# A change to a kernel

A Trainium2 kernel in raw Bass. Each change is traced through the code before it is run; then its result is given, and at the end why.

## The inputs

The reference program's inputs, by name, type and shape:

~~~text
x: float32 [8, 128, 256]
ctx_2048: float32 [8, 128, 256]
mask_BxS2_bk0: bool [8, 128]
mask_BxS2_ik0: int32 [8, 128]
g_xattn: float32 [2]
g_ffn: float32 [2]
L0_ffn_w1: float32 [1024, 256]
L0_ffn_w2: float32 [1024, 256]
L0_ffn_w3: float32 [256, 1024]
L1_xattn_Wq: float32 [256, 256]
L1_xattn_bq: float32 [256]
L1_xattn_Wk: float32 [256, 256]
L1_xattn_bk: float32 [256]
L1_xattn_Wv: float32 [256, 256]
L1_xattn_bv: float32 [256]
L1_xattn_Wo: float32 [256, 256]
L1_xattn_bo: float32 [256]
L1_xattn_ln_gamma: float32 [256]
L1_xattn_ln_beta: float32 [256]
L1_xattn_residual_scale: float32 []
L1_ffn_w_gate: float32 [1024, 256]
L1_ffn_w_up: float32 [1024, 256]
L1_ffn_w_down: float32 [256, 1024]
~~~

## The kernel

This version passes the check below. Parts that the changes do not touch are left out, as marked.

~~~python
import math
from contextlib import ExitStack
import concourse.bass as bass
from concourse import mybir
P = 128
NT = 8
D = 256
DC = D // P
FF = 1024
FC = FF // P
HALF = FF // 2
GS = 64
NH = 16
HD = D // NH
HB32 = 32
CT4 = P // HB32
HPC = P // HD
TG = 512
NG = NT * P // TG
TPG = TG // P
QB = 127.0
Q_EPS = 1e-5
LN_EPS = 1e-5
NEG = 1e30
MAGIC = 1.5 * 2.0 ** 23
CLIP = 50.0
EXP_HI = math.exp(CLIP)
EXP_LO = math.exp(-CLIP)
RES_MAX = 0.3
F32 = mybir.dt.float32
F32R = mybir.dt.float32r
U8 = mybir.dt.uint8
I32 = mybir.dt.int32
ALU = mybir.AluOpType
ACT = mybir.ActivationFunctionType
AX = mybir.AxisListType
def live(u):
    return 0 <= u < NT
def need(eng, sem, value):
    if value > 0:
        eng.wait_ge(sem, value)
def pipeline(step, lag=1):
    for t in range(NT + lag):
        step(t, t % 2)
def gated_block(nc, x, ctx, ctx_t, mask_b, mask_i, scalars, w0_in, w3_0, wqkvo, bq, bk, bv, bo,
                gamma, beta, w1_in, wd_1, ident_in, heads_in, out):
    with ExitStack() as stack:
        def sb(name, shape, dt=F32):
            return stack.enter_context(nc.sbuf_tensor(name, shape, dt))
        def sem(name):
            return stack.enter_context(nc.semaphore(name))
        X = sb("X", [P, NT, D])
        CTX = sb("CTX", [P, NT, D])
        CTXT = sb("CTXT", [P, DC, NT * P])
        MASK8 = sb("MASK8", [P, NT, P], U8)
        MASKS = sb("MASKS", [P, 2, NT, P])
        MASKF = MASKS[:, 0, :, :]
        MASKB = MASKS[:, 1, :, :]
        MASKI = sb("MASKI", [P, NT], I32)
        SC_HI = sb("SC_HI", [P, NT])
        GATES = sb("GATES", [P, 5])
        TANHG = sb("TANHG", [P, 4])
        VG = sb("VG", [P, NT])
        ident = sb("ident", [P, P])
        HM = sb("HM", [P, HPC])
        ONES = sb("ONES", [P, P])
        WARM = sb("WARM", [P, 1])
        MHALF = sb("MHALF", [P, 1])
        WRAW = sb("WRAW", [P, 3, DC * FF])
        SGN = sb("SGN", [P, 3, DC * FF], F32R)
        ABSP = sb("ABSP", [P, 3 * NT])
        ABSS = sb("ABSS", [P, 3])
        WSC = sb("WSC", [P, 3])
        WHI = sb("WHI", [P, 3, DC * FF], F32R)
        WLO = sb("WLO", [P, 3, DC * FF], F32R)
        WQK = sb("WQK", [P, 4, DC, D])
        BQ = sb("BQ", [P, DC])
        BK = sb("BK", [P, DC])
        BV = sb("BV", [P, D])
        BO = sb("BO", [P, D])
        GAM = sb("GAM", [P, D])
        BET = sb("BET", [P, D])
        RES = sb("RES", [P, 1])
        ST = sb("ST", [P, 2, 6])
        STA = sb("STA", [P, NT, 6])
        MVS = sb("MVS", [P, NT, 2])
        RSTD = sb("RSTD", [P, NT])
# ... lines 88 to 93 left out
        XH = sb("XH", [P, 2, D])
        HT = sb("HT", [P, 2, DC, P])
        SM = sb("SM", [P, 2, P])
        NMX = sb("NMX", [P, 2])
        EX = sb("EX", [P, 2, P])
        SUM = sb("SUM", [P, 2])
        RC = sb("RC", [P, 1])
        RR = sb("RR", [P, 1])
        ET = sb("ET", [P, 2, P])
        XSD = sb("XSD", [P, 2, 4])
        XR = sb("XR", [P, 4])
        XV = sb("XV", [P, D])
        XQ = sb("XQ", [P, 2, D])
        XQH = sb("XQH", [P, 2, DC, P], F32R)
        XQL = sb("XQL", [P, 2, DC, P], F32R)
        SIL = sb("SIL", [P, 2, HALF])
        HBQ = sb("HBQ", [P, 4, FF])
        HB = HBQ[:, 0:2, :]
        HSD = sb("HSD", [P, 2, FF // GS])
        HR = sb("HR", [P, 2, FF // GS])
        HQ = HBQ[:, 2:4, :]
        HQH = sb("HQH", [P, FC, P], F32R)
        HQL = sb("HQL", [P, FC, P], F32R)
        V1 = sb("V1", [P, 2, NH, HB32])
        SEL = sb("SEL", [P, 2 * CT4, HB32])
        SPREAD = sb("SPREAD", [P, 2 * DC, P])
        KTA = MASKS[:].rearrange("p a t n -> p (a t n)").rearrange("p (t c n) -> p t c n", t=NT,
                                                                    c=DC)
        VA = CTX
        PAR = sb("PAR", [P, 2])
        BQM = sb("BQM", [P, DC, 2])
        QM = sb("QM", [P, 2, DC, 2, P])
        PR = HBQ[:].rearrange("p (b a) n -> p b (a n)", b=2)
        RD = sb("RD", [P, P // 2])
        OT = sb("OT", [P, D])
        DL = sb("DL", [P, D])
        XD = sb("XD", [P, D])
        PV = sb("PV", [P, D])
        D1 = sb("D1", [P, D])
        D2 = sb("D2", [P, D])
        HTH = SGN[:, 0, :].rearrange("p (c n) -> p c n", c=DC)
        HTL = SGN[:, 1, :].rearrange("p (c n) -> p c n", c=DC)
        GUH = SGN[:, 2, 0:2 * TG].rearrange("p (b n) -> p b n", b=2)
        GUL = SGN[:, 2, 2 * TG:4 * TG].rearrange("p (b n) -> p b n", b=2)
        SG = WRAW[:, 2, 0:2 * TG].rearrange("p (b n) -> p b n", b=2)
        GU = WRAW[:, 2, 2 * TG:4 * TG].rearrange("p (b n) -> p b n", b=2)
        PB = [stack.enter_context(nc.psum_tensor(f"PB{i}", [P, 512], F32)) for i in range(8)]
        def sgn(m, c, a, b):
            return SGN[:, m, c * FF + a:c * FF + b]
        def sgn3(j):
            return SGN[:, 2, j * D:(j + 1) * D]
        def wcol(W, m, c, j):
            return W[:, m, c * FF + j * P:c * FF + (j + 1) * P]
        def wdown(W, j):
            return W[:, 2, j * D:(j + 1) * D]
        def down_bank(g, k):
            return PB[((4, 7), (5, 6))[g % 2][k // 2]][:, (k % 2) * D:(k % 2 + 1) * D]
        def flat(W):
            return W[:].rearrange("p m n -> p (m n)")
        def head_at(h):
            c, j, e = h // HPC, h % HPC // 2, h % 2
            return j * 4 * P + (2 * c + e) * P
        ld = {n: sem("ld_" + n) for n in ("x", "x2", "ctxt", "ctx", "mask", "small", "ident", "w0",
                                          "w3", "qk", "bias", "w1", "wd")}
        set_act, set_dve, set_pool = sem("set_act"), sem("set_dve"), sem("set_pool")
        set_a = sem("set_a")
# ... lines 160 to 165 left out
        x_done = sem("x_done")
        ln_done = sem("ln_done")
        xt_done = sem("xt_done")
        a_ht, a_sc, a_mk, a_mb, a_mx = (sem("a_" + n) for n in ("ht", "sc", "mk", "mb", "mx"))
        a_ex, a_te, a_et, a_ro, a_rc = (sem("a_" + n) for n in ("ex", "te", "et", "ro", "rc"))
        w_sgn, w_abs, w_abs1 = sem("w_sgn"), sem("w_abs"), sem("w_abs1")
        w_hi, w_lo = sem("w_hi"), sem("w_lo")
        wsum, wsc = sem("wsum"), sem("wsc")
        (b_xd, b_xq, b_xh, b_xl, b_gu, b_sil, b_h, b_am, b_sd, b_r, b_v, b_w, b_hq, b_ht, b_hh,
         b_hl, b_y) = (sem("b_" + n) for n in ("xd", "xq", "xh", "xl", "gu", "sil", "h", "am",
                                               "sd", "r", "v", "w", "hq", "ht", "hh", "hl", "y"))
# ... lines 177 to 188 left out
        def _(sp):
            for part, ts in (("x", slice(0, NT // 2)), ("x2", slice(NT // 2, NT))):
                sp.dma_start(X[:, ts, :], x.rearrange("t p d -> p t d")[:, ts, :]
                             ).then_inc(ld[part], 16)
            sp.dma_start(CTXT[:], ctx_t.rearrange("c p n -> p c n")).then_inc(ld["ctxt"], 16)
            sp.dma_start(CTX[:], ctx.rearrange("t p d -> p t d")).then_inc(ld["ctx"], 16)
            sp.dma_start(WRAW[:, 0:2, :].rearrange("p m (c n) -> p m c n", c=DC),
                         w0_in.rearrange("m c p n -> p m c n")).then_inc(ld["w0"], 16)
            sp.dma_start(WRAW[:, 2, :].rearrange("p (j n) -> p j n", j=FC),
                         w3_0.rearrange("j p n -> p j n")).then_inc(ld["w3"], 16)
            sp.dma_start(MASKI[:], mask_i).then_inc(ld["bias"], 16)
            for dst, src in ((BV[:], bv), (BO[:], bo), (GAM[:], gamma), (BET[:], beta)):
                sp.dma_start(dst, src.partition_broadcast(P)).then_inc(ld["bias"], 16)
            for dst, src in ((BQ[:], bq), (BK[:], bk), (HM[:], heads_in)):
                sp.dma_start(dst, src).then_inc(ld["bias"], 16)
            sp.dma_start(WQK[:], wqkvo.rearrange("m c p n -> p m c n")).then_inc(ld["qk"], 16)
            sp.wait_ge(w_sgn, NT)
            sp.wait_ge(w_abs, NT)
            sp.wait_ge(w_abs1, NT)
            sp.dma_start(WRAW[:, 0:2, :].rearrange("p m (c n) -> p m c n", c=DC),
                         w1_in.rearrange("m c p n -> p m c n")).then_inc(ld["w1"], 16)
            sp.dma_start(WRAW[:, 2, :].rearrange("p (j n) -> p j n", j=FC),
                         wd_1.rearrange("j p n -> p j n")).then_inc(ld["wd"], 16)
            o = out.rearrange("(i b) p d -> i p b d", b=2)
            for i in range(NT // 2):
                sp.wait_ge(x_done, 2 * i + 3 * NT + 2)
                sp.dma_start(o[i], X[:, 2 * i:2 * i + 2, :]).then_inc(stored, 16)
            sp.wait_ge(stored, 16 * NT // 2)
        @block.gpsimd
        def _(pool):
            nc.gpsimd.memset(MHALF[:], -0.5).then_inc(set_pool, 1)
            nc.gpsimd.memset(ONES[:], 1.0).then_inc(set_pool, 1)
            nc.gpsimd.memset(V1[:], 0.0).then_inc(set_pool, 1)
            nc.gpsimd.memset(SEL[:], 0.0).then_inc(set_pool, 1)
            pool.wait_ge(set_pool, 4)
            for r in range(2 * CT4):
                nc.gpsimd.memset(SEL[:, r, r:r + 1], 1.0).then_inc(set_pool, 1)
            nc.gpsimd.memset(SEL[:, 0, 2 * CT4:], 1.0).then_inc(set_pool, 1)
            def rstd(t, m):
                pool.wait_ge(ve_ready, m + 3)
                nc.gpsimd.tensor_tensor(RSTD[:, bass.ds(t, 1)], MVS[:, bass.ds(t, 1), 1],
                                        MHALF[:], ALU.pow).then_inc(rstd_ready, 1)
# ... lines 231 to 247 left out
            def halves(buf, p, half):
                return buf[:, p, half * HALF:(half + 1) * HALF].rearrange("p (g s) -> p g s",
                                                                          s=GS)
            def spread(buf, p, half):
                g = HALF // GS
                return buf[:, p, half * g:(half + 1) * g].unsqueeze(2).broadcast_to([P, g, GS])
            def scale_h(t, p, half):
                pool.wait_ge(b_r, 2 * t + half + 1)
                h = halves(HB, p, half)
                nc.gpsimd.tensor_tensor(h, h, spread(HR, p, half), ALU.mult).then_inc(b_v, 1)
            def quantised_h(t, p, half):
                need(pool, b_ht, 2 * t - 3 + half)
                pool.wait_ge(b_w, 4 * t + 2 * half + 2)
                nc.gpsimd.tensor_tensor(halves(HQ, p, half), halves(HB, p, half),
                                        spread(HSD, p, half), ALU.mult).then_inc(b_hq, 1)
            def w_lo_slice(t):
                pool.wait_ge(w_hi, t + 1)
                s = bass.ds(t * D, D)
                nc.gpsimd.tensor_tensor(WLO[:, :, s], WRAW[:, :, s],
                                        WHI[:, :, s].bitcast(F32), ALU.subtract
                                        ).then_inc(w_lo, 1)
            def step_b(t, p):
                if live(t - 1):
                    quantised_h(t - 1, 1 - p, 1)
                if live(t):
                    scale_h(t, p, 0)
                if live(t - 1):
                    w_lo_slice(t - 1)
                if live(t):
                    scale_h(t, p, 1)
                    quantised_h(t, p, 0)
                if live(t - 2):
                    rstd(t - 2, t - 2 + NT)
# ... lines 281 to 324 left out
        def _(dve):
            def stats_sum(t, p, m):
                dve.wait_ge(x_done, m + 1)
                nc.vector.bn_stats(ST[:, p, :], X[:, t, :]).then_inc(st_done, 1)
            def stats_mean(t, p, m):
                dve.wait_ge(st_done, m + 1)
                nc.vector.bn_aggr(MVS[:, t, :], ST[:, p, :]).then_inc(mv_ready, 1)
            def stats_eps(t, m):
                dve.wait_ge(mv_ready, m + 1)
                nc.vector.tensor_scalar(MVS[:, t, 1:2], MVS[:, t, 1:2], LN_EPS, None, ALU.add
                                        ).then_inc(ve_ready, 1)
            def stats(t, p, m):
                stats_sum(t, p, m)
                stats_mean(t, p, m)
                stats_eps(t, m)
            def norm(t, p, stage):
                n = t + stage * NT
                need(dve, xt_done, n - 1)
                if stage == 0:
                    dve.wait_ge(rstd_ready, 1 if t < NT // 2 else 2)
                else:
                    dve.wait_ge(rstd_ready, n - NT + 3)
                nc.vector.tensor_scalar(XH[:, p, :], X[:, t, :], MVS[:, bass.ds(t, 1), 0],
                                        RSTD[:, bass.ds(t, 1)], ALU.subtract, ALU.mult
                                        ).then_inc(ln_done, 1)
            for half in range(2):
                ts = range(half * NT // 2, (half + 1) * NT // 2)
                dve.wait_ge(ld[("x", "x2")[half]], 16)
                for t in ts:
                    nc.vector.bn_stats(STA[:, t, :], X[:, t, :]).then_inc(st_in, 1)
# ... lines 355 to 358 left out
                th = slice(ts[0], ts[-1] + 1)
                nc.vector.tensor_scalar(MVS[:, th, 1], MVS[:, th, 1], LN_EPS, None, ALU.add
                                        ).then_inc(ve_ready, 1)
            norm(0, 0, 0)
            norm(1, 1, 0)
            dve.wait_ge(ld["mask"], 16)
            nc.vector.tensor_copy(MASKF, MASK8[:]).then_inc(set_dve, 1)
            dve.wait_ge(set_dve, 1)
            nc.vector.tensor_scalar(MASKB, MASKF, -1.0, NEG, ALU.add, ALU.mult
                                    ).then_inc(set_dve, 1)
            nc.vector.tensor_reduce(VG[:], MASKF, AX.X, ALU.max).then_inc(set_dve, 1)
            dve.wait_ge(set_dve, 3)
            dve.wait_ge(set_act, 1)
            nc.vector.tensor_scalar(VG[:], VG[:], TANHG[:, 0:1], None, ALU.mult
                                    ).then_inc(set_a, 1)
            def step_a(t, p):
                if live(t):
                    dve.wait_ge(a_sc, t + 1)
                    need(dve, a_ex, t - 1)
                    nc.vector.scalar_tensor_tensor(
                        out=SM[:, p, :], in0=PB[2 + p][:, 0:P], scalar=1.0 / math.sqrt(D),
                        in1=MASKF[:, t, :], op0=ALU.mult, op1=ALU.mult).then_inc(a_mk, 1)
                if live(t - 1):
                    dve.wait_ge(a_ex, t)
                    nc.vector.reciprocal(RC[:], SUM[:, 1 - p:2 - p]).then_inc(a_rc, 1)
                if live(t):
                    dve.wait_ge(a_mk, t + 1)
                    nc.vector.tensor_tensor(SM[:, p, :], SM[:, p, :], MASKB[:, t, :], ALU.add
                                            ).then_inc(a_mb, 1)
                if live(t - 1):
                    dve.wait_ge(a_rc, 2 * t - 1)
                    nc.vector.tensor_tensor(RR[:], RC[:], VG[:, bass.ds(t - 1, 1)], ALU.mult
                                            ).then_inc(a_rc, 1)
                if live(t):
                    dve.wait_ge(a_mb, t + 1)
                    nc.vector.tensor_reduce(NMX[:, p:p + 1], SM[:, p, :], AX.X, ALU.max,
                                            negate=True).then_inc(a_mx, 1)
                if live(t + 2):
                    norm(t + 2, p, 0)
                if live(t - 1):
                    dve.wait_ge(a_rc, 2 * t)
                    dve.wait_ge(a_ro, t)
                    nc.vector.scalar_tensor_tensor(
                        out=X[:, t - 1, :], in0=PB[7 - p][:, 0:D], scalar=RR[:],
                        in1=X[:, t - 1, :], op0=ALU.mult, op1=ALU.add).then_inc(x_done, 1)
                if live(t - 2):
                    stats_mean(t - 2, p, t - 2)
                if live(t - 1):
                    stats_sum(t - 1, 1 - p, t - 1)
                if live(t - 2):
                    stats_eps(t - 2, t - 2)
                if t == 1:
                    dve.wait_ge(ld["w0"], 16)
                if live(t - 2):
                    nc.vector.tensor_reduce(ABSP[:, bass.ds(t - 2, 1)],
                                            WRAW[:, 0, bass.ds((t - 2) * D, D)], AX.X, ALU.add,
                                            apply_absolute_value=True).then_inc(w_abs1, 1)
            dve.wait_ge(set_a, 1)
            pipeline(step_a, lag=0)
            x_groups = [P, D // GS, GS]
            def x_view(buf):
                return buf.rearrange("p (g s) -> p g s", s=GS)
            def x_absmax(t, p):
                dve.wait_ge(ln_done, t + NT + 1)
                nc.vector.tensor_reduce(XSD[:, p, :], x_view(XH[:, p, :]), AX.X, ALU.max,
                                        apply_absolute_value=True).then_inc(b_xd, 1)
            def x_step(t, p):
                dve.wait_ge(b_xd, 5 * t + 1)
                nc.vector.tensor_scalar(XSD[:, p, :], XSD[:, p, :], Q_EPS, 1.0 / QB, ALU.max,
                                        ALU.mult).then_inc(b_xd, 1)
            def x_recip(t, p):
                dve.wait_ge(b_xd, 5 * t + 2)
                nc.vector.reciprocal(XR[:], XSD[:, p, :]).then_inc(b_xd, 1)
            def x_scale(t, p):
                dve.wait_ge(b_xd, 5 * t + 3)
                nc.vector.tensor_tensor(x_view(XV[:]), x_view(XH[:, p, :]),
                                        XR[:].unsqueeze(2).broadcast_to(x_groups), ALU.mult
                                        ).then_inc(b_xd, 1)
            def x_round(t, p):
                dve.wait_ge(b_xd, 5 * t + 4)
                nc.vector.tensor_scalar(XV[:], XV[:], MAGIC, -MAGIC, ALU.add, ALU.add
                                        ).then_inc(b_xd, 1)
            def x_quantised(t, p):
                dve.wait_ge(b_xd, 5 * t + 5)
                nc.vector.tensor_tensor(x_view(XQ[:, p, :]), x_view(XV[:]),
                                        XSD[:, p, :].unsqueeze(2).broadcast_to(x_groups),
                                        ALU.mult).then_inc(b_xq, 1)
            def quant_x(t, p):
                norm(t, p, 1)
                x_absmax(t, p)
                x_step(t, p)
                x_recip(t, p)
                x_scale(t, p)
                x_round(t, p)
                x_quantised(t, p)
# ... lines 454 to 463 left out
            def h_part(p, half):
                return HB[:, p, half * HALF:(half + 1) * HALF]
            def h_groups(half):
                return slice(half * HALF // GS, (half + 1) * HALF // GS)
# ... lines 468 to 480 left out
            def h_step(t, p, half):
                dve.wait_ge(b_am, 2 * t + half + 1)
                nc.vector.tensor_scalar(HSD[:, p, h_groups(half)], HSD[:, p, h_groups(half)],
                                        Q_EPS, 1.0 / QB, ALU.max, ALU.mult).then_inc(b_sd, 1)
            def h_recip(t, p, half):
                dve.wait_ge(b_sd, 2 * t + half + 1)
                nc.vector.reciprocal(HR[:, p, h_groups(half)], HSD[:, p, h_groups(half)]
                                     ).then_inc(b_r, 1)
            def update_b(u, p):
                dve.wait_ge(b_y, 2 * u + 2)
                nc.vector.scalar_tensor_tensor(
                    out=X[:, u, :], in0=PB[7][:, 0:D], scalar=WSC[:, 2:3], in1=X[:, u, :],
                    op0=ALU.mult, op1=ALU.add).then_inc(x_done, 1)
            def lo_h(u, k):
                dve.wait_ge(b_hh, 2 * u + k + 1)
                js = slice(4 * k, 4 * k + 4)
                nc.vector.tensor_tensor(HQL[:, js, :].rearrange("p c n -> p (c n)"), PB[5 + k][:],
                                        HQH[:, js, :].rearrange("p c n -> p (c n)").bitcast(F32),
                                        ALU.subtract).then_inc(b_hl, 1)
            def step_b(t, p):
                u, pu = t + 1, 1 - p
                quant = live(u) and not (t == 0)
                if quant:
                    norm(u, pu, 1)
                    x_absmax(u, pu)
                    x_step(u, pu)
                h_product(t, p, 0)
                if quant:
                    x_recip(u, pu)
                h_absmax(t, p, 0)
                if quant:
                    x_scale(u, pu)
                h_step(t, p, 0)
                if quant:
                    x_round(u, pu)
                h_recip(t, p, 0)
                if quant:
                    x_quantised(u, pu)
                if live(t - 1):
                    lo_h(t - 1, 0)
                if t == 0:
                    lo_x(1, 1)
                h_product(t, p, 1)
                if live(t - 2):
                    update_b(t - 2, p)
                h_absmax(t, p, 1)
                if live(t - 2):
                    stats_sum(t - 2, p, t - 2 + NT)
                h_step(t, p, 1)
                if live(t - 2):
                    stats_mean(t - 2, p, t - 2 + NT)
                h_recip(t, p, 1)
                if quant:
                    lo_x(u, pu)
                if live(t - 2):
                    stats_eps(t - 2, t - 2 + NT)
                if live(t - 1):
                    lo_h(t - 1, 1)
            dve.wait_ge(w_abs1, NT)
            dve.wait_ge(w_abs, NT)
            nc.vector.tensor_reduce(ABSS[:], ABSP[:].rearrange("p (m n) -> p m n", m=3), AX.X,
                                    ALU.add).then_inc(wsum, 1)
            dve.wait_ge(ld["bias"], 16 * 8)
            n0 = 3
            nc.vector.tensor_reduce(PAR[:], HM[:].rearrange("p (j e) -> p e j", e=2), AX.X,
                                    ALU.add).then_inc(set_q, 1)
            dve.wait_ge(set_q, 1)
            nc.vector.tensor_tensor(BQM[:], BQ[:].unsqueeze(2).broadcast_to([P, DC, 2]),
                                    PAR[:].unsqueeze(1).broadcast_to([P, DC, 2]), ALU.mult
                                    ).then_inc(set_q, 1)
            nc.vector.tensor_scalar(SC_HI[:], MASKI[:], 0.5, None, ALU.is_gt).then_inc(set_dve, 1)
            nc.vector.tensor_scalar(RES[:], GATES[:, 4:5], 0.0, RES_MAX, ALU.max, ALU.min
                                    ).then_inc(set_dve, 1)
            dve.wait_ge(set_dve, n0 + 2)
            nc.vector.tensor_scalar(SC_HI[:], SC_HI[:], EXP_HI, EXP_LO, ALU.mult, ALU.max
                                    ).then_inc(set_dve, 1)
            nc.vector.tensor_scalar(BO[:], BO[:], RES[:], None, ALU.mult).then_inc(set_dve, 1)
            nc.vector.tensor_scalar(GAM[:], GAM[:], TANHG[:, 1:2], None, ALU.mult
                                    ).then_inc(set_dve, 1)
            nc.vector.tensor_scalar(BET[:], BET[:], TANHG[:, 1:2], None, ALU.mult
                                    ).then_inc(set_c, 1)
            dve.wait_ge(set_dve, n0 + 5)
            quant_x(1, 1)
            dve.wait_ge(wsum, 2)
            nc.vector.tensor_scalar(WSC[:], PB[5][:, 0:3], 1.0 / (D * FF), None, ALU.mult
                                    ).then_inc(wsc, 1)
            dve.wait_ge(wsc, 1)
            nc.vector.tensor_scalar(WSC[:, 2:3], WSC[:, 2:3], TANHG[:, 2:3], None, ALU.mult
                                    ).then_inc(wsc, 1)
            dve.wait_ge(wsc, 2)
            pipeline(step_b, lag=0)
            norm(0, 0, 2)
            norm(1, 1, 2)
# ... lines 574 to 579 left out
            def gu_d(n):
                b = n % 2
                dve.wait_ge(d_sil, n + 1)
                nc.vector.tensor_tensor(GU[:, b, :], SG[:, b, :], PB[2 * b + 1][:], ALU.mult
                                        ).then_inc(d_g, 1)
# ... lines 585 to 651 left out
            def update_d(g):
                for k in range(TPG):
                    t = TPG * g + k
                    if k == 0:
                        dve.wait_ge(d_sum, g + 1)
                    if k == 2:
                        dve.wait_ge(d_dn, FC * (g + 1))
                    nc.vector.scalar_tensor_tensor(
                        out=X[:, t, :], in0=down_bank(g, k), scalar=TANHG[:, 3:4],
                        in1=X[:, t, :], op0=ALU.mult, op1=ALU.add).then_inc(x_done, 1)
            for n in range(2, NG * FC):
                gu_d(n)
# ... lines 664 to 672 left out
            update_d(NG - 1)
        @block.scalar
        def _(act):
            act.dma_start(ident[:], ident_in).then_inc(ld["ident"], 16)
            act.dma_start(MASK8[:], mask_b.partition_broadcast(P)).then_inc(ld["mask"], 16)
            act.dma_start(GATES[:], scalars.partition_broadcast(P)).then_inc(ld["small"], 16)
            act.wait_ge(ld["small"], 16)
            nc.scalar.activation(TANHG[:], GATES[:, 0:4], ACT.Tanh).then_inc(set_act, 1)
            def warm(func):
                nc.scalar.activation(WARM[:], TANHG[:, 0:1], func).then_inc(set_act, 1)
                warm.count += 1
                act.wait_ge(set_act, warm.count)
            warm.count = 1
            def copy_ht(t, p, bank, ready, used, done, base=0):
                act.wait_ge(ready, t + base + 1)
                need(act, used, t - 1)
                nc.scalar.copy(HT[:, p, :, :].rearrange("p c n -> p (c n)"), PB[bank][:, 0:D]
                               ).then_inc(done, 1)
            def sign_slice(t):
                s = bass.ds(t * 3 * D, 3 * D)
                nc.scalar.activation(flat(SGN)[:, s], flat(WRAW)[:, s], ACT.Sign
                                     ).then_inc(w_sgn, 1)
            def abs_slice(t):
                for k in range(2):
                    chunk = 2 * t + k
                    s = bass.ds((NT + chunk) * D, D)
                    mm = nc.scalar.activation(flat(WHI)[:, s], flat(WRAW)[:, s], ACT.Abs,
                                              accum_out=ABSP[:, bass.ds(NT + chunk, 1)])
                mm.then_inc(w_abs, 1)
            def step_a(t, p):
                if live(t):
                    act.wait_ge(a_mx, t + 1)
                    need(act, a_te, t - 1)
                    need(act, a_rc, 2 * t - 2)
                    nc.scalar.activation(EX[:, p, :], SM[:, p, :], ACT.Exp,
                                         bias=NMX[:, p:p + 1], accum_out=SUM[:, p:p + 1]
                                         ).then_inc(a_ex, 1)
                    act.wait_ge(a_te, t + 1)
                    need(act, a_ro, t - 1)
                    nc.scalar.copy(ET[:, p, :], PB[4 + p][:, 0:P]).then_inc(a_et, 1)
                if live(t + 2):
                    copy_ht(t + 2, p, p, xt_done, a_sc, a_ht)
                if t == 1:
                    act.wait_ge(ld["w0"], 16)
                if t == 2:
                    act.wait_ge(ld["w3"], 16)
                if live(t - 1):
                    sign_slice(t - 1)
                    abs_slice(t - 1)
            copy_ht(0, 0, 0, xt_done, a_sc, a_ht)
            copy_ht(1, 1, 1, xt_done, a_sc, a_ht)
            pipeline(step_a, lag=0)
            sign_slice(NT - 1)
            def hi_x(t, p):
                act.wait_ge(xt_done, t + NT + 1)
                need(act, b_gu, 2 * (t - 1))
                nc.scalar.copy(XQH[:, p, :, :].rearrange("p c n -> p (c n)"), PB[4][:, 0:D]
                               ).then_inc(b_xh, 1)
            def kv_out(t):
                act.wait_ge(c_kv, t + 1)
                for c in range(DC):
                    nc.scalar.activation(KTA[:, bass.ds(t, 1), c, :],
                                         PB[5][:, c * P:(c + 1) * P].unsqueeze(1),
                                         ACT.Identity, bias=BK[:, c:c + 1]).then_inc(c_kt, 1)
                nc.scalar.copy(VA[:, bass.ds(t, 1), :], PB[5][:, D:2 * D].unsqueeze(1)
                               ).then_inc(c_va, 1)
            def hi_slice(t):
                if t == 0:
                    act.wait_ge(ld["w1"], 16)
                    act.wait_ge(ld["wd"], 16)
                s = bass.ds(t * D, D)
                nc.scalar.copy(WHI[:, :, s], WRAW[:, :, s]).then_inc(w_hi, 1)
# ... lines 745 to 754 left out
            def silu(t, half):
                act.wait_ge(b_gu, 2 * t + half + 1)
                need(act, b_h, 2 * t + half - 1)
                nc.scalar.activation(SIL[:, half, :], PB[2 * half][:], ACT.Silu,
                                     scale=WSC[:, 0:1]).then_inc(b_sil, 1)
            def round_h(t, p, half):
                h = HB[:, p, half * HALF:(half + 1) * HALF]
                act.wait_ge(b_v, 2 * t + half + 1)
                nc.scalar.activation(h, h, ACT.Copy, bias=MAGIC).then_inc(b_w, 1)
                act.wait_ge(b_w, 4 * t + 2 * half + 1)
                nc.scalar.activation(h, h, ACT.Copy, bias=-MAGIC).then_inc(b_w, 1)
            def hi_h(u, k):
                act.wait_ge(b_ht, 2 * u + k + 1)
                need(act, b_y, 2 * u + k - 1)
                nc.scalar.copy(HQH[:, 4 * k:4 * k + 4, :].rearrange("p c n -> p (c n)"),
                               PB[5 + k][:]).then_inc(b_hh, 1)
            def step_b(t, p):
                if live(t):
                    silu(t, 0)
                if live(t - 1):
                    round_h(t - 1, 1 - p, 1)
                    hi_h(t - 1, 0)
                if live(t):
                    if t == 0:
                        hi_x(1, 1)
                    silu(t, 1)
                if live(t + 1) and not (t == 0):
                    hi_x(t + 1, 1 - p)
                if live(t):
                    round_h(t, p, 0)
                if live(t - 1):
                    hi_h(t - 1, 1)
                if live(t):
                    kv_out(t)
                    hi_slice(t)
            hi_x(0, 0)
            abs_slice(NT - 1)
            warm(ACT.Silu)
            act.wait_ge(ld["bias"], 16 * 8)
            act.wait_ge(a_mb, NT)
            act.wait_ge(wsc, 2)
            pipeline(step_b, lag=0)
            copy_ht(0, 0, 4, xt_done, c_q, c_ht, 2 * NT)
            round_h(NT - 1, 1, 1)
# ... lines 799 to 801 left out
            def hi_d(u):
                act.wait_ge(d_t, u + 1)
                nc.scalar.copy(HTH[:, :, bass.ds(u * P, P)],
                               PB[6][:, D:2 * D].rearrange("p (c n) -> p c n", c=DC)
                               ).then_inc(d_hh, 1)
            def exp_c(t, p, b):
                act.wait_ge(c_s, 4 * t + b + 1)
                need(act, c_pv, t - 1)
                nc.scalar.activation(PR[:, p, b * 512:(b + 1) * 512], PB[b][:], ACT.Exp,
                                     scale=1.0 / math.sqrt(HD)).then_inc(c_ex, 1)
            def values_out(u):
                act.wait_ge(c_pv, u + 1)
                need(act, c_o, u)
                nc.scalar.copy(PV[:], PB[6][:, 0:D]).then_inc(c_pc, 1)
            def centred(u):
                act.wait_ge(c_of, u + 1)
                need(act, c_d2, u)
                nc.scalar.activation(D1[:], DL[:], ACT.Identity, bias=OFF2[:], scale=RSTD2[:]
                                     ).then_inc(c_d1, 1)
# ... lines 821 to 842 left out
            def silu_d(n):
                b = n % 2
                act.wait_ge(d_gu, n + 1)
                nc.scalar.activation(SG[:, b, :], PB[2 * b][:], ACT.Silu).then_inc(d_sil, 1)
            def hi_gu(n):
                act.wait_ge(d_g, n + 1)
                nc.scalar.copy(GUH[:, n % 2, :], GU[:, n % 2, :]).then_inc(d_gh, 1)
# ... lines 850 to 861 left out
                    centred(NT - 1)
        @block.tensor
        def _(pe):
            pe.wait_ge(ld["ident"], 16)
            pe.wait_ge(set_pool, 2 * CT4 + 5)
            def transpose_x(src, bank, done):
                for c in range(DC):
                    mm = nc.tensor.transpose(PB[bank][:, c * P:(c + 1) * P],
                                             src[:, c * P:(c + 1) * P], ident[:])
                mm.then_inc(done, 1)
            def xt_a(t, p):
                pe.wait_ge(ln_done, t + 1)
                need(pe, a_ht, t - 1)
                transpose_x(XH[:, p, :], p, xt_done)
            def scores_a(t, p):
                pe.wait_ge(a_ht, t + 1)
                need(pe, a_mk, t - 1)
                for c in range(DC):
# ... lines 880 to 883 left out
            def step_a(t, p):
                if live(t + 1):
                    scores_a(t + 1, 1 - p)
                if live(t):
                    pe.wait_ge(a_ex, t + 1)
                    need(pe, a_et, t - 1)
                    nc.tensor.transpose(PB[4 + p][:, 0:P], EX[:, p, :], ident[:]
                                        ).then_inc(a_te, 1)
                if live(t + 2):
                    xt_a(t + 2, p)
                if live(t):
                    pe.wait_ge(a_et, t + 1)
                    need(pe, x_done, t - 1)
                    nc.tensor.matmul(PB[6 + p][:, 0:D], ET[:, p, :], CTX[:, t, :],
                                     start=True, stop=True).then_inc(a_ro, 1)
# ... lines 899 to 904 left out
            def transpose_xq(t, p):
                pe.wait_ge(b_xq, t + 1)
                need(pe, b_xl, t)
                transpose_x(XQ[:, p, :], 4, xt_done)
            def gate_up(t, p, half):
                need(pe, b_h, 2 * t + half - 1)
                a, b = half * HALF, (half + 1) * HALF
                for m in range(2):
                    for c in range(DC):
                        for k, part in enumerate((XQH, XQL)):
                            mm = nc.tensor.matmul(
                                PB[2 * half + m][:], part[:, p, c, :], sgn(m, c, a, b),
                                start=(c == 0 and k == 0), stop=(c == DC - 1 and k == 1))
                mm.then_inc(b_gu, 1)
            def down_b(u, k):
                if k == 0:
                    need(pe, x_done, u + NT)
                pe.wait_ge(b_hl, 2 * u + k + 1)
                for j in range(4 * k, 4 * k + 4):
                    for i, part in enumerate((HQH, HQL)):
                        mm = nc.tensor.matmul(PB[7][:, 0:D], part[:, j, :], sgn3(j),
                                              start=(j == 0 and i == 0),
                                              stop=(j == FC - 1 and i == 1))
                mm.then_inc(b_y, 1)
# ... lines 929 to 951 left out
            def step_b(t, p):
                if live(t):
                    pe.wait_ge(b_xl, t + 1)
                    gate_up(t, p, 0)
                if t == 0:
                    pe.wait_ge(wsum, 1)
                    nc.tensor.matmul(PB[5][:, 0:3], ONES[:], ABSS[:], start=True, stop=True
                                     ).then_inc(wsum, 1)
                    pe.wait_ge(wsc, 1)
                if live(t - 1):
                    transpose_hq(t - 1, 1 - p, 0)
                if live(t - 2):
                    down_b(t - 2, 1)
                if t == 0:
                    transpose_xq(1, 1)
                if live(t):
                    gate_up(t, p, 1)
                if live(t + 1) and not (t == 0):
                    transpose_xq(t + 1, 1 - p)
                if live(t - 1):
                    transpose_hq(t - 1, 1 - p, 1)
                if live(t):
                    kv(t, p)
                if live(t - 1):
                    down_b(t - 1, 0)
# ... lines 977 to 982 left out
            def xt_c(t, p):
                pe.wait_ge(ln_done, t + 1 + 2 * NT)
                need(pe, c_qm, 4 * t)
                transpose_x(XH[:, p, :], 4, xt_done)
# ... lines 987 to 1133 left out
def kernel(**inputs):
# ... lines 1135 to 1139 left out
    args = [nc.dram_tensor(n, a.shape, mybir.dt.from_np(a.dtype), kind="ExternalInput").ap()
            for n, a in arrays.items()]
    out = nc.dram_tensor("out_dram", (NT, P, D), F32, kind="ExternalOutput").ap()
# ... lines 1143 to 1147 left out
    def up(w):
        return w.T.reshape(DC, P, w.shape[0])
    def down(w):
        return w.T.reshape(FC, P, D)
# ... lines 1152 to 1175 left out
~~~

## The check

Each version is built for the chip and then run in the instruction-level simulator with its race detector on. The run must end, and the outputs must be finite and agree with the reference within bounds. A version can fail by a data race, a semaphore race, a deadlock, NaN or inf, wrong values, a read of memory that it has not written, or a refusal by the build. The simulator fills memory that was never written with NaN and refuses most reads of bytes that still belong to an earlier tile.

## Change 1, to the kernel above

~~~diff
--- before.py
+++ after.py
@@ -27,6 +27,7 @@
 EXP_HI = math.exp(CLIP)
 EXP_LO = math.exp(-CLIP)
 RES_MAX = 0.3
+WARMUPS = 14
 F32 = mybir.dt.float32
 F32R = mybir.dt.float32r
 U8 = mybir.dt.uint8
@@ -68,7 +69,7 @@
         MHALF = sb("MHALF", [P, 1])
         WRAW = sb("WRAW", [P, 3, DC * FF])
         SGN = sb("SGN", [P, 3, DC * FF], F32R)
-        ABSP = sb("ABSP", [P, 3 * NT])
+        ABSP = sb("ABSP", [P, NT + 6])
         ABSS = sb("ABSS", [P, 3])
         WSC = sb("WSC", [P, 3])
         WHI = sb("WHI", [P, 3, DC * FF], F32R)
@@ -166,11 +167,11 @@
         x_done = sem("x_done")
         ln_done = sem("ln_done")
         xt_done = sem("xt_done")
-        a_ht, a_sc, a_mk, a_mb, a_mx = (sem("a_" + n) for n in ("ht", "sc", "mk", "mb", "mx"))
+        a_ht, a_sc, a_mk, a_mx = (sem("a_" + n) for n in ("ht", "sc", "mk", "mx"))
         a_ex, a_te, a_et, a_ro, a_rc = (sem("a_" + n) for n in ("ex", "te", "et", "ro", "rc"))
         w_sgn, w_abs, w_abs1 = sem("w_sgn"), sem("w_abs"), sem("w_abs1")
         w_hi, w_lo = sem("w_hi"), sem("w_lo")
-        wsum, wsc = sem("wsum"), sem("wsc")
+        wsum, wsc, wsum3, wsc3 = sem("wsum"), sem("wsc"), sem("wsum3"), sem("wsc3")
         (b_xd, b_xq, b_xh, b_xl, b_gu, b_sil, b_h, b_am, b_sd, b_r, b_v, b_w, b_hq, b_ht, b_hh,
          b_hl, b_y) = (sem("b_" + n) for n in ("xd", "xq", "xh", "xl", "gu", "sil", "h", "am",
                                                "sd", "r", "v", "w", "hq", "ht", "hh", "hl", "y"))
@@ -192,8 +193,10 @@
                              ).then_inc(ld[part], 16)
             sp.dma_start(CTXT[:], ctx_t.rearrange("c p n -> p c n")).then_inc(ld["ctxt"], 16)
             sp.dma_start(CTX[:], ctx.rearrange("t p d -> p t d")).then_inc(ld["ctx"], 16)
-            sp.dma_start(WRAW[:, 0:2, :].rearrange("p m (c n) -> p m c n", c=DC),
-                         w0_in.rearrange("m c p n -> p m c n")).then_inc(ld["w0"], 16)
+            for m in range(2):
+                sp.dma_start(WRAW[:, m, :].rearrange("p (c n) -> p c n", c=DC),
+                             w0_in.rearrange("m c p n -> p m c n")[:, m, :, :]
+                             ).then_inc(ld["w0"], 16)
             sp.dma_start(WRAW[:, 2, :].rearrange("p (j n) -> p j n", j=FC),
                          w3_0.rearrange("j p n -> p j n")).then_inc(ld["w3"], 16)
             sp.dma_start(MASKI[:], mask_i).then_inc(ld["bias"], 16)
@@ -203,10 +206,12 @@
                 sp.dma_start(dst, src).then_inc(ld["bias"], 16)
             sp.dma_start(WQK[:], wqkvo.rearrange("m c p n -> p m c n")).then_inc(ld["qk"], 16)
             sp.wait_ge(w_sgn, NT)
-            sp.wait_ge(w_abs, NT)
+            sp.wait_ge(w_abs, 4)
             sp.wait_ge(w_abs1, NT)
             sp.dma_start(WRAW[:, 0:2, :].rearrange("p m (c n) -> p m c n", c=DC),
                          w1_in.rearrange("m c p n -> p m c n")).then_inc(ld["w1"], 16)
+            sp.wait_ge(w_sgn, NT + 2)
+            sp.wait_ge(w_abs, 6)
             sp.dma_start(WRAW[:, 2, :].rearrange("p (j n) -> p j n", j=FC),
                          wd_1.rearrange("j p n -> p j n")).then_inc(ld["wd"], 16)
             o = out.rearrange("(i b) p d -> i p b d", b=2)
@@ -359,38 +364,37 @@
                 th = slice(ts[0], ts[-1] + 1)
                 nc.vector.tensor_scalar(MVS[:, th, 1], MVS[:, th, 1], LN_EPS, None, ALU.add
                                         ).then_inc(ve_ready, 1)
-            norm(0, 0, 0)
-            norm(1, 1, 0)
-            dve.wait_ge(ld["mask"], 16)
-            nc.vector.tensor_copy(MASKF, MASK8[:]).then_inc(set_dve, 1)
-            dve.wait_ge(set_dve, 1)
-            nc.vector.tensor_scalar(MASKB, MASKF, -1.0, NEG, ALU.add, ALU.mult
-                                    ).then_inc(set_dve, 1)
-            nc.vector.tensor_reduce(VG[:], MASKF, AX.X, ALU.max).then_inc(set_dve, 1)
-            dve.wait_ge(set_dve, 3)
-            dve.wait_ge(set_act, 1)
-            nc.vector.tensor_scalar(VG[:], VG[:], TANHG[:, 0:1], None, ALU.mult
-                                    ).then_inc(set_a, 1)
+                if half == 0:
+                    norm(0, 0, 0)
+                    norm(1, 1, 0)
+                    dve.wait_ge(ld["mask"], 16)
+                    nc.vector.tensor_scalar(MASKB, MASK8[:], -1.0, NEG, ALU.add, ALU.mult
+                                            ).then_inc(set_dve, 1)
+            def valid_gate():
+                dve.wait_ge(set_dve, 1)
+                nc.vector.tensor_reduce(VG[:], MASKB, AX.X, ALU.max).then_inc(set_dve, 1)
+                dve.wait_ge(set_dve, 2)
+                dve.wait_ge(set_act, 1)
+                nc.vector.tensor_scalar(VG[:], VG[:], -0.5, TANHG[:, 0:1], ALU.is_gt, ALU.mult
+                                        ).then_inc(set_a, 1)
             def step_a(t, p):
                 if live(t):
                     dve.wait_ge(a_sc, t + 1)
                     need(dve, a_ex, t - 1)
                     nc.vector.scalar_tensor_tensor(
                         out=SM[:, p, :], in0=PB[2 + p][:, 0:P], scalar=1.0 / math.sqrt(D),
-                        in1=MASKF[:, t, :], op0=ALU.mult, op1=ALU.mult).then_inc(a_mk, 1)
+                        in1=MASKB[:, t, :], op0=ALU.mult, op1=ALU.add).then_inc(a_mk, 1)
                 if live(t - 1):
                     dve.wait_ge(a_ex, t)
                     nc.vector.reciprocal(RC[:], SUM[:, 1 - p:2 - p]).then_inc(a_rc, 1)
-                if live(t):
-                    dve.wait_ge(a_mk, t + 1)
-                    nc.vector.tensor_tensor(SM[:, p, :], SM[:, p, :], MASKB[:, t, :], ALU.add
-                                            ).then_inc(a_mb, 1)
                 if live(t - 1):
                     dve.wait_ge(a_rc, 2 * t - 1)
+                    if t == 1:
+                        dve.wait_ge(set_a, 1)
                     nc.vector.tensor_tensor(RR[:], RC[:], VG[:, bass.ds(t - 1, 1)], ALU.mult
                                             ).then_inc(a_rc, 1)
                 if live(t):
-                    dve.wait_ge(a_mb, t + 1)
+                    dve.wait_ge(a_mk, t + 1)
                     nc.vector.tensor_reduce(NMX[:, p:p + 1], SM[:, p, :], AX.X, ALU.max,
                                             negate=True).then_inc(a_mx, 1)
                 if live(t + 2):
@@ -407,13 +411,15 @@
                     stats_sum(t - 1, 1 - p, t - 1)
                 if live(t - 2):
                     stats_eps(t - 2, t - 2)
-                if t == 1:
+                if t == 0:
+                    valid_gate()
+                if t == 3:
                     dve.wait_ge(ld["w0"], 16)
-                if live(t - 2):
-                    nc.vector.tensor_reduce(ABSP[:, bass.ds(t - 2, 1)],
-                                            WRAW[:, 0, bass.ds((t - 2) * D, D)], AX.X, ALU.add,
-                                            apply_absolute_value=True).then_inc(w_abs1, 1)
-            dve.wait_ge(set_a, 1)
+                for k in {3: (0, 1), 4: (2, 3), 5: (4, 5), 6: (6,), 7: (7,)}.get(t, ()):
+                    nc.vector.tensor_reduce(ABSP[:, k:k + 1], WRAW[:, 0, k * D:(k + 1) * D],
+                                            AX.X, ALU.add, apply_absolute_value=True
+                                            ).then_inc(w_abs1, 1)
+            dve.wait_ge(set_dve, 1)
             pipeline(step_a, lag=0)
             x_groups = [P, D // GS, GS]
             def x_view(buf):
@@ -497,6 +503,10 @@
                 nc.vector.tensor_tensor(HQL[:, js, :].rearrange("p c n -> p (c n)"), PB[5 + k][:],
                                         HQH[:, js, :].rearrange("p c n -> p (c n)").bitcast(F32),
                                         ALU.subtract).then_inc(b_hl, 1)
+            def down_scale():
+                dve.wait_ge(wsum3, 2)
+                nc.vector.tensor_scalar(WSC[:, 2:3], PB[7][:, D:D + 1], 1.0 / (D * FF),
+                                        TANHG[:, 2:3], ALU.mult, ALU.mult).then_inc(wsc3, 1)
             def step_b(t, p):
                 u, pu = t + 1, 1 - p
                 quant = live(u) and not (t == 0)
@@ -536,12 +546,19 @@
                     stats_eps(t - 2, t - 2 + NT)
                 if live(t - 1):
                     lo_h(t - 1, 1)
+                if t == 0:
+                    dve.wait_ge(w_abs, 6)
+                    nc.vector.tensor_reduce(ABSS[:, 2:3], ABSP[:, NT + 4:NT + 6], AX.X, ALU.add
+                                            ).then_inc(wsum3, 1)
+                if t == 1:
+                    down_scale()
             dve.wait_ge(w_abs1, NT)
-            dve.wait_ge(w_abs, NT)
-            nc.vector.tensor_reduce(ABSS[:], ABSP[:].rearrange("p (m n) -> p m n", m=3), AX.X,
-                                    ALU.add).then_inc(wsum, 1)
+            dve.wait_ge(w_abs, 4)
+            nc.vector.tensor_reduce(ABSS[:, 0:1], ABSP[:, 0:NT], AX.X, ALU.add).then_inc(wsum, 1)
+            nc.vector.tensor_reduce(ABSS[:, 1:2], ABSP[:, NT:NT + 4], AX.X, ALU.add
+                                    ).then_inc(wsum, 1)
             dve.wait_ge(ld["bias"], 16 * 8)
-            n0 = 3
+            n0 = 2
             nc.vector.tensor_reduce(PAR[:], HM[:].rearrange("p (j e) -> p e j", e=2), AX.X,
                                     ALU.add).then_inc(set_q, 1)
             dve.wait_ge(set_q, 1)
@@ -561,13 +578,10 @@
                                     ).then_inc(set_c, 1)
             dve.wait_ge(set_dve, n0 + 5)
             quant_x(1, 1)
-            dve.wait_ge(wsum, 2)
-            nc.vector.tensor_scalar(WSC[:], PB[5][:, 0:3], 1.0 / (D * FF), None, ALU.mult
+            dve.wait_ge(wsum, 3)
+            nc.vector.tensor_scalar(WSC[:, 0:2], PB[5][:, 0:2], 1.0 / (D * FF), None, ALU.mult
                                     ).then_inc(wsc, 1)
             dve.wait_ge(wsc, 1)
-            nc.vector.tensor_scalar(WSC[:, 2:3], WSC[:, 2:3], TANHG[:, 2:3], None, ALU.mult
-                                    ).then_inc(wsc, 1)
-            dve.wait_ge(wsc, 2)
             pipeline(step_b, lag=0)
             norm(0, 0, 2)
             norm(1, 1, 2)
@@ -673,9 +687,9 @@
             update_d(NG - 1)
         @block.scalar
         def _(act):
+            act.dma_start(GATES[:], scalars.partition_broadcast(P)).then_inc(ld["small"], 16)
+            act.dma_start(MASK8[:], mask_b.partition_broadcast(P)).then_inc(ld["mask"], 16)
             act.dma_start(ident[:], ident_in).then_inc(ld["ident"], 16)
-            act.dma_start(MASK8[:], mask_b.partition_broadcast(P)).then_inc(ld["mask"], 16)
-            act.dma_start(GATES[:], scalars.partition_broadcast(P)).then_inc(ld["small"], 16)
             act.wait_ge(ld["small"], 16)
             nc.scalar.activation(TANHG[:], GATES[:, 0:4], ACT.Tanh).then_inc(set_act, 1)
             def warm(func):
@@ -688,17 +702,23 @@
                 need(act, used, t - 1)
                 nc.scalar.copy(HT[:, p, :, :].rearrange("p c n -> p (c n)"), PB[bank][:, 0:D]
                                ).then_inc(done, 1)
-            def sign_slice(t):
-                s = bass.ds(t * 3 * D, 3 * D)
+            def sign_slice(k):
+                s = bass.ds(k * 2 * D, 2 * D)
                 nc.scalar.activation(flat(SGN)[:, s], flat(WRAW)[:, s], ACT.Sign
                                      ).then_inc(w_sgn, 1)
-            def abs_slice(t):
-                for k in range(2):
-                    chunk = 2 * t + k
-                    s = bass.ds((NT + chunk) * D, D)
-                    mm = nc.scalar.activation(flat(WHI)[:, s], flat(WRAW)[:, s], ACT.Abs,
-                                              accum_out=ABSP[:, bass.ds(NT + chunk, 1)])
-                mm.then_inc(w_abs, 1)
+            def abs_slice(k):
+                s = bass.ds(DC * FF + k * 2 * D, 2 * D)
+                nc.scalar.activation(flat(WHI)[:, s], flat(WRAW)[:, s], ACT.Abs,
+                                     accum_out=ABSP[:, NT + k:NT + k + 1]).then_inc(w_abs, 1)
+            def sign_w3(k):
+                if k == 0:
+                    act.wait_ge(ld["w3"], 16)
+                s = slice(k * FF, (k + 1) * FF)
+                nc.scalar.activation(SGN[:, 2, s], WRAW[:, 2, s], ACT.Sign).then_inc(w_sgn, 1)
+            def abs_w3(k):
+                s = slice(k * FF, (k + 1) * FF)
+                nc.scalar.activation(WHI[:, 2, s], WRAW[:, 2, s], ACT.Abs,
+                                     accum_out=ABSP[:, NT + 4 + k:NT + 5 + k]).then_inc(w_abs, 1)
             def step_a(t, p):
                 if live(t):
                     act.wait_ge(a_mx, t + 1)
@@ -712,13 +732,15 @@
                     nc.scalar.copy(ET[:, p, :], PB[4 + p][:, 0:P]).then_inc(a_et, 1)
                 if live(t + 2):
                     copy_ht(t + 2, p, p, xt_done, a_sc, a_ht)
-                if t == 1:
+                if t == 3:
                     act.wait_ge(ld["w0"], 16)
-                if t == 2:
-                    act.wait_ge(ld["w3"], 16)
-                if live(t - 1):
+                    for k in range(3):
+                        sign_slice(k)
+                if t == 4:
+                    act.wait_ge(ld["w0"], 32)
+                if t >= 4:
                     sign_slice(t - 1)
-                    abs_slice(t - 1)
+                    abs_slice(t - 4)
             copy_ht(0, 0, 0, xt_done, a_sc, a_ht)
             copy_ht(1, 1, 1, xt_done, a_sc, a_ht)
             pipeline(step_a, lag=0)
@@ -776,8 +798,12 @@
                     hi_h(t - 1, 0)
                 if live(t):
                     if t == 0:
+                        sign_w3(1)
                         hi_x(1, 1)
                     silu(t, 1)
+                if t == 0:
+                    abs_w3(0)
+                    abs_w3(1)
                 if live(t + 1) and not (t == 0):
                     hi_x(t + 1, 1 - p)
                 if live(t):
@@ -788,11 +814,11 @@
                     kv_out(t)
                     hi_slice(t)
             hi_x(0, 0)
-            abs_slice(NT - 1)
             warm(ACT.Silu)
+            sign_w3(0)
             act.wait_ge(ld["bias"], 16 * 8)
-            act.wait_ge(a_mb, NT)
-            act.wait_ge(wsc, 2)
+            act.wait_ge(a_mk, NT)
+            act.wait_ge(wsc, 1)
             pipeline(step_b, lag=0)
             copy_ht(0, 0, 4, xt_done, c_q, c_ht, 2 * NT)
             round_h(NT - 1, 1, 1)
@@ -862,6 +888,9 @@
                     centred(NT - 1)
         @block.tensor
         def _(pe):
+            pe.wait_ge(set_pool, 2)
+            for _ in range(WARMUPS):
+                nc.tensor.matmul(PB[7][:, 0:P], ONES[:], ONES[:], start=True, stop=True)
             pe.wait_ge(ld["ident"], 16)
             pe.wait_ge(set_pool, 2 * CT4 + 5)
             def transpose_x(src, bank, done):
@@ -917,6 +946,9 @@
                                 start=(c == 0 and k == 0), stop=(c == DC - 1 and k == 1))
                 mm.then_inc(b_gu, 1)
             def down_b(u, k):
+                if u == 0 and k == 0:
+                    pe.wait_ge(w_sgn, NT + 2)
+                    pe.wait_ge(wsc3, 1)
                 if k == 0:
                     need(pe, x_done, u + NT)
                 pe.wait_ge(b_hl, 2 * u + k + 1)
@@ -953,9 +985,13 @@
                 if live(t):
                     pe.wait_ge(b_xl, t + 1)
                     gate_up(t, p, 0)
+                if t == 1:
+                    pe.wait_ge(wsum3, 1)
+                    nc.tensor.matmul(PB[7][:, D:D + 1], ONES[:], ABSS[:, 2:3], start=True,
+                                     stop=True).then_inc(wsum3, 1)
                 if t == 0:
-                    pe.wait_ge(wsum, 1)
-                    nc.tensor.matmul(PB[5][:, 0:3], ONES[:], ABSS[:], start=True, stop=True
+                    pe.wait_ge(wsum, 2)
+                    nc.tensor.matmul(PB[5][:, 0:2], ONES[:], ABSS[:, 0:2], start=True, stop=True
                                      ).then_inc(wsum, 1)
                     pe.wait_ge(wsc, 1)
                 if live(t - 1):
~~~

### Trace

1. Hunks in order.
- WARMUPS = 14; ABSP goes from 24 to 14 columns; a_mb is removed; wsum3 and wsc3 are added.
- SP: the w0 load becomes two DMAs (m=0, m=1), both on ld["w0"]. The w1 reload waits w_sgn 8, w_abs 4, w_abs1 8. The wd reload waits w_sgn 10, w_abs 6.
- DVE: early norms; MASKB straight from MASK8; valid_gate; a fused mask in SM; ABSP column sums at trips 3 to 7; ABSS in parts; down_scale; n0 = 2; WSC columns 0:2.
- ACT: DMA order, 512-column sign and abs slices, sign_w3, abs_w3, waits on ld["w0"] 16 and 32.
- PE: warmup matmuls into PB[7], a column of PB[7] for the w3 sum, new waits in down_b.

2. ABSP. Columns 0..7 come from DVE, NT+k for k=0..3 from abs_slice, and NT+4, NT+5 from abs_w3: 14 columns, matching the shape. Each reduce reads only written columns: 0:8 after w_abs1 8, 8:12 after w_abs 4, 12:14 after w_abs 6.

3. Slice coverage. DC*FF = 2048. sign_slice covers 512 columns: k = 0, 1, 2 at t=3, k = 3..6 at t=4..7, k=7 after the pipeline. That is 8 slices, 4096 columns, m=0 and m=1 complete, w_sgn 8. abs_slice(t-4) gives k=0..3 over columns 2048..4095, w_abs 4. sign_w3 adds two, making 10; abs_w3 makes w_abs 6. All constants agree.

4. The split load of w0. The writes are
`sp.dma_start(WRAW[:, m, :]...).then_inc(ld["w0"], 16)` for m = 0 and 1, back to back with no wait between. The total is 32. Readers: DVE at t=3 runs `dve.wait_ge(ld["w0"], 16)` and then reads `WRAW[:, 0, k * D:(k + 1) * D]` for k = 0..7 through t=7, never waiting for 32. ACT at t=3 waits for 16 and signs slices 0, 1, 2 (columns 0..1535 of m=0), then waits 32 at t=4.
Does 16 mean that the m=0 DMA landed? Each DMA's 16 is made of increments from the DMA engines as each finishes. The Trainium skill's page "DMA: Bandwidth & Descriptors" says that two DMAs in flight sharing one semaphore can fill each other's count, and that completion is not FIFO per issuing engine. So 16 can be made of, say, 10 from m=0 and 6 from m=1, with part of m=0 not landed.

5. Could another wait save it? DVE between the DMAs' issue and t=3 waits on a_*, x_done, set_*, the mask semaphore and those of the norm and statistics steps, such as xt_done, rstd_ready, st_done and mv_ready; none is incremented after w0's m=0 data. Before sign slice 0, ACT waits on a_mx, a_te and the like, unrelated to w0 in the printed lines. On SP the next waits come after w3, bias and qk are issued, and they guard the reload only. Nothing printed holds m=1 back until m=0 has completed.
Compare ld["bias"], with eight DMAs: its printed waits ask for 16 * 8, the full total, and the x halves use separate names x and x2. The wait for 16 out of 32 is a different form: it can be met by increments of either DMA. The suspicion stands.

6. Mask rewrite. MASK8 is 0 or 1, so MASKB is -1e30 or 0. The row maximum is 0 if any element is valid, otherwise -1e30; is_gt -0.5 gives 1 or 0, times TANHG. A masked score s - 1e30 rounds to -1e30 as before. A fully masked row gives exp(0) = 1 and a sum of 128, finite, multiplied by a gate of 0. VG is read at t=1 after set_a 1; valid_gate ran at t=0 and needs only set_dve and set_act 1. Values hold.

7. a_mb removed. NMX waits a_mk t+1, which now marks the finished SM. ACT waits a_mk 8 before kv_out overwrites KTA over MASKS, and VG's read of MASKB was awaited by set_dve 2. RR's overwrite at trip t follows the stats_sum wait on x_done in the previous trip. Closed.

8. set_dve: 2 before n0; SC_HI and RES make 4 = n0+2; three more make 7 = n0+5. The printed waits match. Waits in left-out lines cannot be checked.

9. Early norm. norm(0) and norm(1) wait rstd_ready 1, which belongs to the first half's ve_ready increment. The pool lines that do it are left out, but the same value of 1 served t < 4 before. No printed line makes that first rstd depend on the second half.

10. Warmups. ONES is the second pool memset, set_pool 2. PB[7][:, 0:128] fits one bank, operands are fp32 in SBUF, and later writers of PB[7] are on PE; DVE reads PB[7] only after a later a_ro.

11. w3 sum. DVE at t=0 writes ABSS[:, 2:3], wsum3 1; PE at t=1 multiplies into PB[7][:, 256:257], wsum3 2; DVE reads and raises wsc3; PE's down_b(0,0) waits wsc3 1 before its start=True touches that bank. update_b(0) at t=2 waits b_y 2, which follows wsc3, so WSC[:, 2:3] is complete. DVE's trip 1 before down_scale needs transpose_hq(0) and gate_up(1), issued on PE before down_b(0,0): no printed cycle.

12. Reload cycle. ACT's hi_slice(0) waits ld["wd"], which waits w_sgn 10 and w_abs 6; sign_w3(1) and abs_w3 are issued earlier in ACT's trip 0. sgn3 in down_b waits w_sgn 10. wsum reaches 2 from DVE and 3 from PE, and the waits agree. No deadlock follows from these.

13. Weighing. Mask algebra, counts, the PB[7] handoff and the reload order close on printed lines. The wait for 16 on ld["w0"], shared by two unserialised DMAs, does not. Its data consequence is a read of WRAW m=0 unordered with its DMA, but the wait itself is the first thing at fault, because increments of either DMA can meet it on any schedule with both in flight. The forecast is a semaphore race at the t=3 waits, with a data race on the same bytes as the neighbouring reading.

Verdict before the run: it fails with a semaphore race (chance of passing: 12 in 100).

### Result

The version failed with a semaphore race.

~~~text
SemaphoreRace: DVE (I-480) waits for semaphore $107 ld_w0 >= 16, which can be met by SP (I-56) (incremented it to 16) and also by SP (I-57) (incremented it to 32): on hardware the wait may pass after either.
~~~

## Trying a fix

Step 4 found this fault: DVE I-480 is its t=3 wait for `ld_w0` >= 16, while SP I-56 (m=0, to 16) and I-57 (m=1, to 32) share semaphore $107. Each DMA needs its own semaphore, and ACT's wait for 32 must name the second.

~~~diff
--- before.py
+++ after.py
@@ -156,5 +156,5 @@
             return j * 4 * P + (2 * c + e) * P
         ld = {n: sem("ld_" + n) for n in ("x", "x2", "ctxt", "ctx", "mask", "small", "ident", "w0",
-                                          "w3", "qk", "bias", "w1", "wd")}
+                                          "w0b", "w3", "qk", "bias", "w1", "wd")}
         set_act, set_dve, set_pool = sem("set_act"), sem("set_dve"), sem("set_pool")
         set_a = sem("set_a")
@@ -197,5 +197,5 @@
                 sp.dma_start(WRAW[:, m, :].rearrange("p (c n) -> p c n", c=DC),
                              w0_in.rearrange("m c p n -> p m c n")[:, m, :, :]
-                             ).then_inc(ld["w0"], 16)
+                             ).then_inc(ld[("w0", "w0b")[m]], 16)
             sp.dma_start(WRAW[:, 2, :].rearrange("p (j n) -> p j n", j=FC),
                          w3_0.rearrange("j p n -> p j n")).then_inc(ld["w3"], 16)
@@ -738,5 +738,5 @@
                         sign_slice(k)
                 if t == 4:
-                    act.wait_ge(ld["w0"], 32)
+                    act.wait_ge(ld["w0b"], 16)
                 if t >= 4:
                     sign_slice(t - 1)
~~~

`ld_w0` now receives only the m=0 DMA, so 16 is its full count for DVE and for ACT at t=3. ACT waits for `ld_w0b` before `abs_slice(0)` first reads m=1, and slice 3 still lies in the m=0 half already awaited. One more semaphore is used, and no wait order changes. The remaining risk is a fault elsewhere in the change that the first one hid, chiefly in lines left out. Chance of passing: 86 in 100.

The patched version passed the check.

The run confirms that a separate semaphore for each DMA removes the reported race. It shows no second fault in the simulator, and the patched version was not run on a chip. The patch cures the fault. It costs one more semaphore and keeps the split load and the early start on m=0. Waiting for 32 on the shared semaphore at both t=3 waits would also do, but would hold the m=0 reads until m=1 had landed.

## Why change 1 failed

The Trainium skill's DMA page gives the deciding rule: up to 16 engines finish independently, and completion is not FIFO per issuing engine. With both DMAs in flight, a partial count on their shared semaphore therefore does not show which DMA landed. On a chip DVE or ACT could read stale or unwritten bytes, so the fault can occur there too; this was not run on a chip.

The original kernel loaded both matrices with one DMA, so its wait for 16 was the full count.

The trace in hindsight. The forecast was right. Step 4 decided it, and step 5 ruled out any other printed order. The message reports DVE's wait; ACT's equal wait at t == 3 is not named, but the patch covers it by the same split. The second reading, a data race on the m=0 bytes, is the consequence of the same wait, and the patched version does not have it. That version's pass agrees with the closings of the mask, PB[7] and reload steps in the simulator. Steps 8, 9 and 11 rested partly on left-out lines: any other set_dve waits, the first rstd and `transpose_hq`.

To carry over. When one DMA is split into several that share a semaphore, check every wait below the new total: such a wait does not show which of them has landed, unless the increments that it does not count are ordered after the wait or after those that it counts. Issue order on one queue does not give that order.
